# A change to a kernel

A Trainium2 kernel in raw Bass. Each change is traced through the code before it is run; then its result is given, and at the end why.

## The inputs

From the reference program:

~~~python
kernel_name = 'mk_perceiver_d1_seqx_r2_171e0f'
~~~

The reference program's inputs, by name, type and shape:

~~~text
x: float32 [16, 64, 512]
ctx_1024: float32 [16, 1601, 512]
L0_xattn_Wq: float32 [512, 512]
L0_xattn_Wk: float32 [512, 512]
L0_xattn_Wv: float32 [512, 512]
L0_xattn_Wp: float32 [512, 512]
L0_xattn_bp: float32 [512]
L0_attn_Wq: float32 [512, 512]
L0_attn_bq: float32 [512]
L0_attn_Wk: float32 [512, 512]
L0_attn_bk: float32 [512]
L0_attn_Wv: float32 [512, 512]
L0_attn_bv: float32 [512]
L0_attn_Wo: float32 [512, 512]
L0_attn_bo: float32 [512]
L0_ffn_W_fc: float32 [2048, 512]
L0_ffn_W_proj: float32 [512, 2048]
~~~

## The kernel

This version passes the check below. Parts that the changes do not touch are left out, as marked.

~~~python
import numpy as np
import concourse.bass as bass
from concourse import mybir
from contextlib import ExitStack
F32 = mybir.dt.float32
F32R = mybir.dt.float32r
ALU = mybir.AluOpType
ACT = mybir.ActivationFunctionType
AX = mybir.AxisListType
B, N, M, D = 16, 64, 1601, 512
H, DH = 16, 32
FF = 2048
P = 128
DC = D // P
MP = M + M % 2
TOK = B * N
TT = TOK // P
# ... lines 18 to 23 left out
NBLK = H * DH // P
HB = P // DH
HQ = HB * N
# ... lines 27 to 30 left out
STORED = (B - 1) * N
# ... lines 32 to 34 left out
assert PLACES % RING == 0
ACT_N = KEYS + JT // 2
DVE_N = JT - JT // 2
TREE_N = 7
# ... lines 39 to 44 stand in the diff
    return P if t < JT - 1 else JL
def place(unit):
    return unit if unit < KEYS else unit + 1
def before_in_ring(unit):
# ... lines 49 to 69 left out
def three_passes(pe, out, left, right):
    for c in range(DC):
        for n, (a, b) in enumerate(((0, 0), (1, 0), (0, 1))):
            mm = pe.matmul(out, left(a, c), right(b, c),
                           start=(c == 0 and n == 0), stop=(c == DC - 1 and n == 2))
    return mm
def reached(eng, sem, count):
    if isinstance(count, int) and count <= 0:
        return
    eng.wait_ge(sem, count)
# ... lines 80 to 84 left out
class Context:
    def __init__(self, nc, ctx):
        self.raw = ctx.enter_context(nc.sbuf_tensor("y_raw", [P, DC * MP], F32))
        self.parts = ctx.enter_context(nc.sbuf_tensor("y_parts", [P, 2, DC, MP], F32R))
        self.keep = ctx.enter_context(nc.sbuf_tensor("w_keep", [P, 2, DC, D], F32R))
        raw = self.raw
        parts = self.parts[:].rearrange("p s c m -> p s (c m)")
        self.rows = raw[:, 0:DC * TOK]
        self.w_raw = raw[:, DC * TOK:DC * TOK + DC * D].rearrange("p (c e) -> p c e", c=DC)
        self.att = parts[:, :, 0:DC * TOK].rearrange("p s (c t) -> p s c t", c=DC)
        side = BY_QUARTER[-1] + TILES_LEFT * P
        assert side + D <= MP and 2 * D <= side
        self.w_side = [self.parts[:, :, :, at:at + D] for at in (side, 0, D)]
    def outputs(self, s, q):
        return self.parts[:, s, :, BY_QUARTER[q]:BY_QUARTER[q] + tiles_of(q) * P]
    def attended(self, s, c, t):
        at = BY_QUARTER[t // TILES] + t % TILES * P
        return self.parts[:, s, c, at:at + P]
# ... lines 103 to 108 left out
class Shared:
    def __init__(self, nc, ctx, context):
        sb = lambda n, s, d=F32: ctx.enter_context(nc.sbuf_tensor(n, s, d))
        sem = lambda n: ctx.enter_context(nc.semaphore(n))
        self.wk_s, self.wv_s = context.keep, sb("wv_s", [P, 2, DC, D], F32R)
        self.k_sb = sb("k_sb", [P, 2, MK])
        self.context = context
        self.y_in = [sem(f"y_in{q}") for q in range(KC)]
        self.y_hi_ok, self.y_lo_ok = sem("y_hi_ok"), sem("y_lo_ok")
        self.q_out = sem("q_out")
def prologue(nc, x, yT, wq, wk, wv, q_dram, sh, ident, ones):
    ctx = ExitStack()
    with ctx:
        sb = lambda n, s, d=F32: ctx.enter_context(nc.sbuf_tensor(n, s, d))
        sem = lambda n: ctx.enter_context(nc.semaphore(n))
        HALF = TT // 2
# ... lines 125 to 129 left out
        xnT = sb("p_xnT", [P, DC, TOK])
# ... lines 131 to 136 left out
        x_in, wq_in = [sem("p_x_in0"), sem("p_x_in1")], sem("p_wq_in")
        w_in = [sem("p_wk_in"), sem("p_wv_in")]
        ident_ok, ln_step, root_ok, xn_ok = sem("p_ident"), sem("p_ln_step"), sem("p_root"), sem("p_xn")
        xt_ps, xt_ok, q_ps, q_ok = sem("p_xt_ps"), sem("p_xt_ok"), sem("p_q_ps"), sem("p_q_ok")
        w_hi = sem("p_w_hi")
        block = ctx.enter_context(nc.Block())
        @block.sync
        def _(sp):
            for half in range(2):
                at = slice(half * HALF * P, (half + 1) * HALF * P)
                sp.dma_start(x_rows[:, half * HALF:(half + 1) * HALF],
                             x[at].rearrange("(t p) d -> p t d", p=P)).then_inc(x_in[half], 16)
            sp.dma_start(wq_sb[:], wq.rearrange("(c p) e -> p c e", p=P)).then_inc(wq_in, 16)
            for q in range(KC):
                at, w = kchunk(q)
                sp.dma_start(y.raw[:, DC * at:DC * (at + w)], yT[0, :, DC * at:DC * (at + w)]).then_inc(sh.y_in[q], 16)
            for n, w in enumerate((wk, wv)):
                sp.dma_start(wraw[:, n], w.rearrange("(c p) e -> p c e", p=P)).then_inc(w_in[n], 16)
            for i in range(NBLK):
                sp.wait_ge(q_ok, 2 * i + 2)
                sp.dma_start(q_dram[:, i, :], qs[:, i]).then_inc(sh.q_out, 16)
        @block.gpsimd
        def _(pool):
            pool.memset(ident[:], 0.0).then_inc(ident_ok, 1)
# ... lines 161 to 166 left out
        def _(dve):
            for t in range(TT):
                if t % HALF == 0:
                    dve.wait_ge(x_in[t // HALF], 16)
# ... lines 171 to 184 left out
            dve.tensor_scalar(ve[:, 3, :], ve[:, 4, :], -0.5, 1.5, ALU.mult, ALU.add).then_inc(ln_step, 1)
# ... lines 186 to 188 left out
            for t in range(TT):
                dve.tensor_scalar(x_rows[:, t, :], x_rows[:, t, :], mv[:, t, 0:1], ve[:, 4, t:t + 1],
                                  ALU.subtract, ALU.mult).then_inc(xn_ok, 1)
            for q in range(KC):
                dve.wait_ge(sh.y_hi_ok, q + 1)
                dve.tensor_tensor(y.part(1, q), y.quarter(q), y.part(0, q).bitcast(F32),
                                  ALU.subtract).then_inc(sh.y_lo_ok, 1)
            for n, dst in enumerate((sh.wk_s, sh.wv_s)):
                dve.wait_ge(w_hi, n + 1)
                dve.tensor_tensor(dst[:, 1], wraw[:, n], dst[:, 0].bitcast(F32), ALU.subtract)
        @block.scalar
        def _(act):
            act.wait_ge(ln_step, 2 * TT + 1)
            act.activation(ve[:, 1, :], ve[:, 0, :], ACT.Sqrt).then_inc(root_ok, 1)
            for t in range(TT):
                act.wait_ge(xt_ps, t + 1)
                act.activation(xnT[:, :, t * P:(t + 1) * P],
                               ps[t % 4][:].rearrange("p (c q) -> p c q", c=DC), ACT.Copy).then_inc(xt_ok, 1)
            def weights(n):
                act.wait_ge(w_in[n], 16)
                act.activation((sh.wk_s, sh.wv_s)[n][:, 0], wraw[:, n], ACT.Copy).then_inc(w_hi, 1)
            def high(q):
                act.wait_ge(sh.y_in[q], 16)
                act.activation(y.part(0, q), y.quarter(q), ACT.Copy).then_inc(sh.y_hi_ok, 1)
# ... lines 213 to 221 left out
        def _(pe):
            pe.wait_ge(ident_ok, 2)
            for t in range(TT):
# ... lines 225 to 227 left out
                for c in range(DC):
                    mm = pe.transpose(ps[t % 4][:, c * P:(c + 1) * P], x_rows[:, t, c * P:(c + 1) * P], ident[:])
# ... lines 230 to 232 left out
            for n in range(NQ):
                i, half = n // 2, n % 2
                if n >= 4:
                    pe.wait_ge(q_ok, n - 3)
                for c in range(DC):
# ... lines 238 to 244 stand in the diff
        sem = lambda n: ctx.enter_context(nc.semaphore(n))
        y, k_sb = sh.context, sh.k_sb
        y_in, y_hi_ok, y_lo_ok = sh.y_in, sh.y_hi_ok, sh.y_lo_ok
        v_sb = sb("v_sb", [P, JT, D])
        q_sb = sb("q_sb", [P, NBLK, N])
        prob = sb("prob", [P, NBLK, JT, HQ])
        fold = sb("fold", [P, NBLK + 1, HQ])
        peak_rows = sb("peak_rows", [P, HQ])
        peak = sb("peak", [P, 2])
# ... lines 254 to 260 stand in the diff
        q_in, s_full, s_out = sem("q_in"), sem("s_full"), sem("s_out")
        tree, turn_ok, peak_ok = sem("tree"), sem("turn_ok"), sem("peak_ok")
        spread_ok, row_ok, sub_ok, exp_ok = sem("spread_ok"), sem("row_ok"), sem("sub_ok"), sem("exp_ok")
# ... lines 264 to 269 stand in the diff
        def bank(unit):
            return ring[place(unit) % RING]
        def last_bank(i):
            return ring[i] if i < RING else small_ps
# ... lines 274 to 276 left out
        def row(n):
# ... lines 278 to 288 left out
        def _(sp):
            def load(batch, q):
                at, w = kchunk(q)
                sp.dma_start(y.raw[:, DC * at:DC * (at + w)],
                             yT[bass.ds(batch, 1), :, DC * at:DC * (at + w)].rearrange("a p m -> (a p) m")
                             ).then_inc(y_in[q], 16)
            def load_q(batch):
                sp.dma_start(q_sb[:], q_dram[:, :, bass.ds(batch * N, N)]).then_inc(q_in, 16)
            def store(batch):
                sp.wait_ge(o_out, NBLK * (batch + 1))
                sp.dma_start(o_dram[:, :, bass.ds(batch * N, N)], o_sb[:]).then_inc(o_stored, 16)
            sp.wait_ge(sh.q_out, 16 * NBLK)
            load_q(0)
            with sp.Fori(0, B - 1) as b:
                for q in range(KC):
                    sp.wait_ge(y_lo_ok, KC * b + q + 1)
                    load(b + 1, q)
                sp.wait_ge(s_full, 2 * NBLK * (b + 1))
                load_q(b + 1)
                store(b)
            sp.wait_ge(y_lo_ok, KC * B)
            sp.dma_start(y.w_raw, wp.rearrange("(c p) e -> p c e", p=P)).then_inc(wp_in, 16)
            sp.wait_ge(o_stored, 16 * (B - 1))
# ... lines 312 to 317 stand in the diff
                done, at = len(PIECES) * (NBLK * b + i), SUMS * (NBLK * b + i)
                acc = fold[:, i, :]
                pool.wait_ge(turn_ok, NBLK * b + i + 1)
                pool.wait_ge(exp_ok, done + 1)
                pool.tensor_tensor(acc, prob[:, i, 0, :], prob[:, i, 1, :], ALU.add).then_inc(sum_step, 1)
                for t in range(2, JT):
# ... lines 324 to 327 left out
                    pool.tensor_tensor(acc[0:m], acc[0:m], prob[0:m, i, t, :], ALU.add).then_inc(sum_step, 1)
            with pool.Fori(0, B) as b:
# ... lines 330 to 332 left out
        def _(act):
            def key(b, i, c):
                if c == 0:
                    reached(act, s_full, 2 * NBLK * b + 2 * i - 2)
                at, w = kchunk(c)
                unit = KC * i + c
                act.wait_ge(full, UNITS * b + unit + 1)
                act.activation(k_sb[:, i % 2, at:at + w], bank(unit)[:, 0:w], ACT.Copy).then_inc(act_out, 1)
            def value(b, t):
                if t == 1:
                    reached(act, pv_ok, NBLK * b)
                act.wait_ge(full, UNITS * b + KEYS + t + 1)
                act.activation(v_sb[:, t, :], bank(KEYS + t)[:], ACT.Copy).then_inc(act_out, 1)
            def score(b, i, h):
                a, z = half_tiles(h)
                if h == 0:
                    reached(act, pv_ok, NBLK * b + i + 1 - NBLK)
                act.wait_ge(s_full, 2 * NBLK * b + 2 * i + h + 1)
                act.activation(prob[:, i, a:z, :].rearrange("p t (g q) -> p t g q", g=HB),
                               s_ps[:, :, 0:(z - a) * N].rearrange("p g (t q) -> p t g q", q=N),
                               ACT.Copy).then_inc(s_out, 1)
# ... lines 354 to 359 left out
            def high(b, q):
                act.wait_ge(y_in[q], 16 * (b + 1))
                act.wait_ge(full, UNITS * (b - 1) + KEYS + LAST_V[q] + 1)
                act.activation(y.part(0, q), y.quarter(q), ACT.Copy).then_inc(y_hi_ok, 1)
            def gather(q):
                act.wait_ge(o_back[q], 16)
                act.wait_ge(full, UNITS * (B - 1) + KEYS + LAST_V[q] + 1)
# ... lines 367 to 384 left out
            def values_phase(b, more):
# ... lines 386 to 395 left out
                else:
                    act.wait_ge(wp_in, 16)
                    act.activation(y.keep[:, 0], y.w_raw, ACT.Copy).then_inc(wp_hi, 1)
# ... lines 399 to 425 left out
            act.wait_ge(o_out, NBLK * B)
            act.activation(last_part(0), o_sb[:], ACT.Copy).then_inc(out_hi, 1)
        @block.vector
        def _(dve):
            def value(b, t):
                if t == 0:
                    reached(dve, pv_ok, NBLK * b)
                m = jtile(t)
                dve.wait_ge(full, UNITS * b + KEYS + t + 1)
                dve.tensor_copy(v_sb[0:m, t, :], bank(KEYS + t)[0:m, :]).then_inc(dve_out, 1)
            def wide(i):
                return fold[:, i::NBLK - i, :]
            def largest(b, i, h):
                at = TREE_N * (NBLK * b + i)
                if h == 0:
                    reached(dve, pv_ok, NBLK * b + i + 1 - NBLK)
                    dve.wait_ge(s_out, 2 * NBLK * b + 2 * i + 1)
                    dve.tensor_tensor(wide(i), prob[:, i, 0:2, :], prob[:, i, 2:4, :], ALU.max).then_inc(tree, 1)
                    dve.wait_ge(tree, at + 1)
                    dve.tensor_tensor(wide(i), wide(i), prob[:, i, 4:6, :], ALU.max).then_inc(tree, 1)
                    return
                dve.wait_ge(s_out, 2 * NBLK * b + 2 * i + 2)
                for n, t in enumerate((6, 8, 10)):
                    dve.wait_ge(tree, at + 2 + n)
                    dve.tensor_tensor(wide(i), wide(i), prob[:, i, t:t + 2, :], ALU.max).then_inc(tree, 1)
# ... lines 451 to 460 left out
            def subtract(b, i):
                dve.wait_ge(row_ok, NBLK * b + i + 1)
                for n in range(len(PIECES)):
                    dve.tensor_tensor(piece(i, n), piece(i, n), row(n), ALU.subtract).then_inc(sub_ok, 1)
            def output(b, i, at=small_ps, share=rec[:]):
# ... lines 466 to 468 left out
                dve.wait_ge(rec_ok, block + 1)
                if i == 0:
                    reached(dve, o_stored, 16 * b)
                dve.tensor_tensor(o_sb[:, i, :], at[:, 0:N], share, ALU.mult).then_inc(o_out, 1)
# ... lines 473 to 479 stand in the diff
                                  ALU.subtract).then_inc(y_lo_ok, 1)
            def keys_phase(b, past):
                if past:
# ... lines 483 to 487 left out
                for i in (1, 2):
                    peaks(b, i - 1)
                    largest(b, i, 0)
                    subtract(b, i - 1)
# ... lines 492 to 494 left out
            def values_phase(b, more):
# ... lines 496 to 498 left out
                subtract(b, 2)
# ... lines 500 to 506 left out
                subtract(b, 3)
                value(b, 8)
                if more:
# ... lines 510 to 516 stand in the diff
                else:
                    gather(0)
                value(b, 12)
                if more:
# ... lines 521 to 525 left out
            with dve.Fori(1, B - 1) as b:
                keys_phase(b, True)
                values_phase(b, True)
            keys_phase(B - 1, True)
            values_phase(B - 1, False)
            output(B - 1, 0, last_bank(0), q_sb[:, 0, :])
            gather(2)
            output(B - 1, 1, last_bank(1), q_sb[:, 1, :])
            output(B - 1, 2, last_bank(2), q_sb[:, 2, :])
            output(B - 1, 3, last_bank(3), q_sb[:, 3, :])
            dve.wait_ge(out_hi, len(BY_QUARTER) + 1)
            dve.tensor_tensor(last_part(1), o_sb[:], last_part(0).bitcast(F32), ALU.subtract)
        @block.tensor
        def _(pe):
            def emptied(b, unit):
# ... lines 541 to 543 left out
                if u >= KEYS and (u - KEYS) % 2 == 0:
                    reached(pe, dve_out, DVE_N * b + (u - KEYS) // 2 + 1)
                elif u >= KEYS:
                    reached(pe, act_out, ACT_N * b + KEYS + (u - KEYS) // 2 + 1)
                else:
                    reached(pe, act_out, ACT_N * b + u + 1)
            def keys(b, i, c):
# ... lines 551 to 555 left out
                three_passes(pe, bank(unit)[:, 0:w], lambda s, d: sh.wk_s[:, s, d, i * P:(i + 1) * P],
                             lambda s, d: y.parts[:, s, d, at:at + w]).then_inc(full, 1)
            def values(b, t):
                m = jtile(t)
                emptied(b, KEYS + t)
                three_passes(pe, bank(KEYS + t)[0:m, :], lambda s, d: y.parts[:, s, d, t * P:t * P + m],
                             lambda s, d: sh.wv_s[:, s, d, :]).then_inc(full, 1)
            def scores(b, i, h):
# ... lines 564 to 569 left out
                for t in range(a, z):
                    for g in range(HB):
                        rows = slice(g * DH, (g + 1) * DH)
# ... lines 573 to 577 left out
            def turn(b, i):
# ... lines 579 to 591 left out
            def weigh(b, i, at=small_ps):
                block = NBLK * b + i
                if i == 0:
                    pe.wait_ge(act_out, ACT_N * (b + 1))
                    pe.wait_ge(dve_out, DVE_N * (b + 1))
                pe.wait_ge(exp_ok, len(PIECES) * (block + 1))
                for t in range(JT):
                    m = jtile(t)
                    for g in range(HB):
                        pe.matmul(at[g * DH:(g + 1) * DH, 0:N], v_sb[0:m, t, (HB * i + g) * DH:(HB * i + g + 1) * DH],
                                  prob[0:m, i, t, g * N:(g + 1) * N], start=(t == 0), stop=(t == JT - 1))
                pe.wait_ge(sum_step, SUMS * (block + 1))
                for g in range(HB):
                    mm = pe.matmul(at[g * DH:(g + 1) * DH, N:2 * N], ones[:, 0:DH], fold[:, i, g * N:(g + 1) * N],
                                   start=True, stop=True)
                mm.then_inc(pv_ok, 1)
            def batch(b, past):
# ... lines 609 to 620 left out
                if past:
                    small_output(b - 1, 0)
                    weigh(b - 1, 1)
                keys(b, 1, 3)
                for i in (2, 3):
# ... lines 626 to 630 left out
                    turn(b, i - 2)
# ... lines 632 to 636 left out
                    if past:
                        small_rows(b, i - 2)
                        weigh(b - 1, i)
# ... lines 640 to 646 left out
                turn(b, 2)
# ... lines 648 to 651 left out
                    values(b, t)
                small_rows(b, 2)
                turn(b, 3)
                values(b, 6)
# ... lines 656 to 671 stand in the diff
        self.product, self.turn = product, turn
        self.xn = rows.rearrange("p (t d) -> p t d", t=TT)
        self.stats, self.mv, self.ve = sb("stats", [P, TT, 6]), sb("mv", [P, TT, 2]), sb("ve", [P, 5, TT])
        self.biased, self.added, self.step, self.var_ok, self.root_ok = (
# ... lines 676 to 682 stand in the diff
    def pe_turn(self, pe, tiles):
        for t in tiles:
            pe.wait_ge(self.xn_ok, t + 1)
            if t >= 4:
                pe.wait_ge(self.lo_ok, t - 3)
            for c in range(DC):
                mm = pe.transpose(self.turn[t % 4][:, c * P:(c + 1) * P], self.xn[:, t, c * P:(c + 1) * P],
                                  self.ident[:])
            mm.then_inc(self.turned, 1)
    def act_root(self, act, half):
        at = slice(half * self.HALF, (half + 1) * self.HALF)
        act.wait_ge(self.var_ok, half + 1)
        act.activation(self.ve[:, 1, at], self.ve[:, 0, at], ACT.Sqrt).then_inc(self.root_ok, 1)
    def act_high(self, act, tiles):
        for t in tiles:
            act.wait_ge(self.turned, t + 1)
            act.activation(self.xnT[:, 0, :, t * P:(t + 1) * P],
                           self.turn[t % 4].rearrange("p (c q) -> p c q", c=DC), ACT.Copy).then_inc(self.hi_ok, 1)
    def dve_low(self, dve, tiles):
        for t in tiles:
            dve.wait_ge(self.hi_ok, t + 1)
            dve.tensor_tensor(self.xnT[:, 1, :, t * P:(t + 1) * P],
                              self.turn[t % 4].rearrange("p (c q) -> p c q", c=DC),
                              self.xnT[:, 0, :, t * P:(t + 1) * P].bitcast(F32), ALU.subtract).then_inc(self.lo_ok, 1)
    def dve_add(self, dve, tiles):
# ... lines 708 to 714 stand in the diff
            self.n += 1
    def dve_norm(self, dve, half):
        mv, ve, step = self.mv, self.ve, self.step
        tiles = range(half * self.HALF, (half + 1) * self.HALF)
        at = slice(half * self.HALF, (half + 1) * self.HALF)
# ... lines 720 to 733 left out
        dve.tensor_scalar(ve[:, 3, at], ve[:, 4, at], -0.5, 1.5, ALU.mult, ALU.add).then_inc(step, 1)
        self.n += 1
        dve.wait_ge(step, self.n)
        dve.tensor_tensor(ve[:, 4, at], ve[:, 2, at], ve[:, 3, at], ALU.mult).then_inc(step, 1)
        self.n += 1
        dve.wait_ge(step, self.n)
# ... lines 740 to 746 stand in the diff
    GROUPS = [range(0, 4), range(4, 6), range(6, 8)]
    LAST_TILES = GROUPS[-1]
    BANKS = [(0, 1, 2, 3), (0, 1), (2, 3)]
    ALL = len(GROUPS) * FB
# ... lines 751 to 753 left out
    RAW, WIDE, OWN, HELD, AS, HS, HB = 3, 6, 5, 13, 2, 3, 4
# ... lines 755 to 757 left out
    HALF = OutputAndNorm.HALF
    AHEAD = 2
    EARLY = 1
    QK = 2 * NBLK * 2
    ctx = ExitStack()
    with ctx:
        sb = lambda n, s, d=F32: ctx.enter_context(nc.sbuf_tensor(n, s, d))
# ... lines 765 to 778 stand in the diff
            sa = lambda n, s, d=F32: attn.enter_context(nc.sbuf_tensor(n, s, d))
            qT, kT = sa("qT", [P, NBLK, TOK]), sa("kT", [P, NBLK, TOK])
            al_sb = sa("al_sb", [P, 4, 4 * N])
            w_qk = sa("aw_raw", [P, 2, DC, D])
# ... lines 783 to 787 left out
        bp_row, bo_row = bias_rows[:, 0:D], bias_rows[:, D:2 * D]
        w_raw, w_s = [w_qk[:, 0], w_qk[:, 1], context.w_raw], context.w_side
        v_sb = context.rows.rearrange("p (t d) -> p t d", t=TT)
        v_sw = w_qk[:].rearrange("p a c e -> p (a c) e")
        pT = context.w_raw.rearrange("p c e -> p (c e)").rearrange("p (k j b n) -> p k j b n", k=2, j=H // 2, b=2)
        att = xnT
        relu, sq = context.w_raw[:, 0:2], context.w_raw[:, 2:4]
# ... lines 795 to 801 stand in the diff
        wo_in, wo_hi, wo_lo, al_in = sem("wo_in"), sem("wo_hi"), sem("wo_lo"), sem("al_in")
        sw_in = [sem(f"sa_sw_in{n}") for n in range(TT // 2)]
        s_full, s_out, max_ok, sub_ok, exp_ok = sem("sa_s_full"), sem("sa_s_out"), sem("sa_max"), sem("sa_sub"), sem("sa_exp")
        sum_ok, rec_ok, pr_ok = sem("sa_sum"), sem("sa_rec"), sem("sa_pr")
        turned, pT_ok, pv_ok, o_hi, o_lo = (sem("sa_turned"), sem("sa_pT"), sem("sa_pv"), sem("sa_o_hi"), sem("sa_o_lo"))
        w_in = [sem(f"f_w_in{n}") for n in range(RAW)]
        w_hi, w_lo, h_full, relu_ok, sq_ok, h_hi, h_lo = (sem("f_w_hi"), sem("f_w_lo"), sem("f_h_full"), sem("f_relu"),
                                                          sem("f_sq"), sem("f_h_hi"), sem("f_h_lo"))
        y_part, y_out, spike, done, stored = (sem("f_y_part"), sem("f_y_out"), sem("f_spike"), sem("f_done"),
                                              sem("f_stored"))
        last_first = sem("f_last_first")
        block = ctx.enter_context(nc.Block())
        def att_tile(a, c, t):
            return att[:, a, c, t * P:(t + 1) * P]
        def turn_bank(t, n):
            bank = t_bank if t < 5 else wide[2 * ((t - 5) % 2) + n]
# ... lines 818 to 820 left out
        def qk_bank(u):
            return wide[u % 4] if u < 8 else t_bank if u == 9 else ring
        def v_bank(t):
            return t_bank if t == 1 else ring
# ... lines 825 to 828 left out
        def place_of(load):
            slot = load % HELD
            if slot < WIDE:
                return context.parts[:].rearrange("p s c m -> p s (c m)")[:, :, slot * 2 * D:(slot + 1) * 2 * D]
# ... lines 833 to 835 left out
            return context.keep[:].rearrange("p s c e -> p s (c e)")[:, :, at:at + 2 * D]
# ... lines 837 to 840 left out
        def _(sp):
            def swapped(pair):
                at = slice(2 * pair, 2 * pair + 2)
                sp.wait_ge(v_out, 2 * pair + 2)
# ... lines 845 to 860 stand in the diff
                swapped(pair)
            sp.wait_ge(s_full, TT)
            for n in range(LOADS):
                if n >= RAW:
                    sp.wait_ge(w_lo, n - RAW + 1)
                sp.dma_start(f_raw[:, n % RAW, :], w_ffn[n % FB]).then_inc(w_in[n % RAW], 16)
            for t in range(TT):
                sp.wait_ge(done, t + 1)
                sp.dma_start(out[t * P:(t + 1) * P, :], x_sb[:, t, :]).then_inc(stored, 16)
            sp.wait_ge(stored, 16 * TT)
        @block.gpsimd
        def _(pool):
            def subtract(t):
                k = t % CHAIN
                pool.wait_ge(max_ok, t + 1)
                pool.tensor_tensor(sc[:, k], sc[:, k], small[:, k, 0, :].unsqueeze(2).broadcast_to((P, H, N)),
                                   ALU.subtract).then_inc(sub_ok, 1)
            def divide(t):
                k = t % CHAIN
                pool.wait_ge(rec_ok, t + 1)
                pool.tensor_tensor(sc[:, k], sc[:, k], small[:, k, 2, :].unsqueeze(2).broadcast_to((P, H, N)),
# ... lines 882 to 890 stand in the diff
                pool.tensor_tensor(x_sb[:, t, :], x_sb[:, t, :], bo_row, ALU.add).then_inc(so.biased, 1)
            subtract(0)
            subtract(1)
            divide(0)
            subtract(2)
            divide(1)
            divide(2)
            subtract(3)
            divide(3)
            subtract(4)
            subtract(5)
            divide(4)
            divide(5)
            subtract(6)
            divide(6)
            subtract(7)
            divide(7)
            for n in range(LOADS):
                w = place_of(n)
                pool.wait_ge(w_hi, n + 1)
                pool.tensor_tensor(w[:, 1], f_raw[:, n % RAW, :], w[:, 0].bitcast(F32), ALU.subtract).then_inc(w_lo, 1)
        @block.scalar
        def _(act):
            def attention_weights(n):
                act.wait_ge(aw_in[n], 16)
                act.activation(w_s[n][:, 0], w_raw[n], ACT.Copy).then_inc(aw_hi, 1)
# ... lines 917 to 924 left out
            def copy(t, n):
                if n == 0:
                    reached(act, pv_ok, t - 1)
# ... lines 928 to 944 left out
                if n >= HS:
                    act.wait_ge(y_part, n - HS + 1)
                act.activation(h_s[:, n % HS, 0, 0:w], sq[:, n % AS, 0:w], ACT.Copy).then_inc(h_hi, 1)
            co.act_root(act, 0)
# ... lines 949 to 955 stand in the diff
                qk(u)
            co.act_high(act, range(HALF, TT))
            attention_weights(2)
            for u in range(4, 8):
                qk(u)
            act.wait_ge(wo_in, 16)
            act.activation(context.keep[:, 0], context.w_raw, ACT.Copy).then_inc(wo_hi, 1)
# ... lines 963 to 1010 left out
            for n in range(ALL + 1):
                if n == EARLY:
                    so.act_high(act, range(HALF, TT))
                if n < ALL:
# ... lines 1015 to 1018 left out
                    act.activation(relu[:, n % AS, 0:w], h_ps[n % HB][:, 0:w], ACT.Relu).then_inc(relu_ok, 1)
# ... lines 1020 to 1030 left out
        def _(dve):
            def attention_weights(n):
                dve.wait_ge(aw_hi, n + 1)
                dve.tensor_tensor(w_s[n][:, 1], w_raw[n], w_s[n][:, 0].bitcast(F32), ALU.subtract).then_inc(aw_lo, 1)
            def value(t):
                dve.wait_ge(v_full, t + 1)
                dve.tensor_tensor(v_sb[:, t, :], v_bank(t), bv_sb[:], ALU.add).then_inc(v_out, 1)
            def soft(t):
# ... lines 1039 to 1042 left out
                elif t == CHAIN - 1:
                    dve.wait_ge(so.biased, TT)
                dve.scalar_tensor_tensor(sc[:, k].rearrange("p (g i) n -> p g (i n)", g=4), s_ps[:, :, 0:4 * N],
                                         SCALE, al_sb[:], ALU.mult, ALU.add).then_inc(s_out, 1)
                dve.wait_ge(s_out, t + 1)
                dve.tensor_reduce(small[:, k, 0, :], sc[:, k], AX.X, ALU.max).then_inc(max_ok, 1)
            def normal(t):
                k = t % CHAIN
                dve.wait_ge(exp_ok, t + 1)
                dve.tensor_reduce(small[:, k, 1, :], sc[:, k], AX.X, ALU.add).then_inc(sum_ok, 1)
                dve.wait_ge(sum_ok, t + 1)
                dve.reciprocal(small[:, k, 2, :], small[:, k, 1, :]).then_inc(rec_ok, 1)
            def low(t):
                dve.wait_ge(o_hi, t + 1)
                for a in range(2):
                    dst = att[:, :, a::2, t * P:(t + 1) * P].rearrange("p s i (b q) -> p s b i q", b=2)
                    ins = dve.tensor_tensor(dst[:, 1], o_ps[:, a], dst[:, 0].bitcast(F32), ALU.subtract)
                ins.then_inc(o_lo, 1)
            def neuron(t, k, y, total):
                if k == 0:
                    return dve.tensor_scalar(total, y, LEVELS[0], None, ALU.is_gt)
                if k == STEPS:
                    return dve.scalar_tensor_tensor(x_sb[:, t, :], total, 1.0 / STEPS, x_sb[:, t, :],
                                                    ALU.mult, ALU.add)
                return dve.scalar_tensor_tensor(total, y, LEVELS[k], total, ALU.is_gt, ALU.add)
# ... lines 1068 to 1080 left out
            def square(n):
# ... lines 1082 to 1085 left out
                dve.scalar_tensor_tensor(sq[:, n % AS, 0:w], h_ps[n % HB][:, 0:w], 0.0, relu[:, n % AS, 0:w],
                                         ALU.max, ALU.mult).then_inc(sq_ok, 1)
            def hidden_low(n):
                w = tokens(n)[1]
                dve.wait_ge(h_hi, n + 1)
                dve.tensor_tensor(h_s[:, n % HS, 1, 0:w], sq[:, n % AS, 0:w], h_s[:, n % HS, 0, 0:w].bitcast(F32),
                                  ALU.subtract).then_inc(h_lo, 1)
            co.dve_add(dve, range(HALF))
# ... lines 1094 to 1102 stand in the diff
            attention_weights(2)
            dve.wait_ge(bv_in, 16)
            dve.wait_ge(al_in, 16)
            value(0)
# ... lines 1107 to 1110 left out
            dve.tensor_tensor(context.keep[:, 1], context.w_raw, context.keep[:, 0].bitcast(F32),
                              ALU.subtract).then_inc(wo_lo, 1)
# ... lines 1113 to 1135 left out
            so.dve_add(dve, range(0, 1))
            low(4)
            so.dve_add(dve, range(1, 2))
            normal(7)
            low(5)
            so.dve_add(dve, range(2, 3))
            low(6)
            so.dve_add(dve, range(3, 4))
# ... lines 1144 to 1183 left out
        def _(pe):
            def cross_out(tiles):
                for t in tiles:
                    if t >= 4:
                        pe.wait_ge(co.added, t - 3)
                    co.pe_product(pe, t, context.attended, context.keep)
            def qk(u):
                half, n, i = qk_unit(u)
                pe.wait_ge(aw_lo, n + 1)
                pe.wait_ge(co.lo_ok, HALF * (half + 1))
                if u < 4:
                    pe.wait_ge(co.added, HALF + u + 1)
# ... lines 1196 to 1203 left out
                three_passes(pe, qk_bank(u), lambda a, c: w_s[n][:, a, c, i * P:(i + 1) * P],
                             lambda a, c: xnT[:, a, c, half * 512:(half + 1) * 512]).then_inc(qk_full, 1)
            def value(t):
                pe.wait_ge(aw_lo, 3)
                if t < 2:
                    pe.wait_ge(co.lo_ok, TT)
# ... lines 1210 to 1215 left out
            def scores(t):
                if t % HALF == 0:
                    pe.wait_ge(qk_out, 8 * (t // HALF + 1))
                reached(pe, s_out, t)
                for i in range(4):
                    for g in range(4):
                        rows = slice(g * DH, (g + 1) * DH)
# ... lines 1223 to 1227 left out
            def transposes(t, n):
# ... lines 1229 to 1234 left out
                elif t < 7:
                    pe.wait_ge(s_out, TT)
# ... lines 1237 to 1244 left out
            def weigh(t):
                if t % 2 == 0:
                    pe.wait_ge(sw_in[t // 2], 32)
                pe.wait_ge(pT_ok, 2 * t + 2)
                reached(pe, o_lo, t)
                for pair in range(2):
                    for b in range(2):
                        for a in range(2):
                            rows, i = slice(a * N, (a + 1) * N), 2 * pair + a
                            for g in range(4):
                                v = v_sb if a == b else v_sw
                                mm = pe.matmul(o_ps[g * DH:(g + 1) * DH, a, b, pair, :],
                                               v[rows, t, (4 * i + g) * DH:(4 * i + g + 1) * DH],
                                               pT[rows, t % 2, 2 * g + pair, b, :], start=True, stop=True)
                mm.then_inc(pv_ok, 1)
            def self_out(t):
# ... lines 1261 to 1270 left out
                so.pe_product(pe, t, att_tile, context.keep)
            def hidden(n):
                at, w = tokens(n)
                pe.wait_ge(w_lo, load_of(n) + 1)
                if n >= HB:
                    pe.wait_ge(sq_ok, n - HB + 1)
                elif n >= 1:
                    pe.wait_ge(so.added, TT - HB + n + 1)
                if n == 0 or n == FB:
                    pe.wait_ge(so.lo_ok, TT if n else HALF)
                fc = place_of(load_of(n)).rearrange("p s (m c f) -> p s m c f", m=2, c=DC)
                three_passes(pe, h_ps[n % HB][:, 0:w], lambda a, c: fc[:, a, 0, c, :],
                             lambda a, c: xnT[:, a, c, at]).then_inc(h_full, 1)
            def project(n):
# ... lines 1285 to 1290 left out
                for k, bank in enumerate(BANKS[group]):
                    for m, (a, b) in enumerate(((0, 0), (1, 0), (0, 1))):
                        mm = pe.matmul(y_ps[bank], h_s[:, n % HS, a, k * P:(k + 1) * P],
                                       place_of(load_of(n))[:, b, D:2 * D],
                                       start=(f == 0 and m == 0), stop=(f == FB - 1 and m == 2))
# ... lines 1296 to 1304 stand in the diff
            for u in range(4, 8):
                qk(u)
            value(0)
            scores(0)
# ... lines 1309 to 1319 left out
            weigh(0)
# ... lines 1321 to 1324 left out
            weigh(1)
# ... lines 1326 to 1333 left out
            weigh(2)
# ... lines 1335 to 1339 left out
            weigh(3)
# ... lines 1341 to 1345 left out
            weigh(4)
# ... lines 1347 to 1349 left out
            weigh(5)
# ... lines 1351 to 1353 left out
            weigh(6)
# ... lines 1355 to 1358 left out
            weigh(7)
            self_out(5)
            so.pe_turn(pe, range(HALF))
            self_out(6)
            self_out(7)
            for n in range(ALL + AHEAD):
                if n < ALL:
                    hidden(n)
                if n == EARLY:
                    so.pe_turn(pe, range(HALF, TT))
                if n >= AHEAD:
                    project(n - AHEAD)
def perceiver(nc, x, yT, xwq, xwk, xwv, xwp, xbp, awq, abq, awk, abk, awv, abv, awo, abo, w_ffn, alibi,
              out, q_dram, o_dram):
    ctx = ExitStack()
    with ctx:
# ... lines 1375 to 1388 stand in the diff
    from concourse.bass_utils import run_bass_kernel_spmd
    y = np.zeros((B, D, MP), np.float32)
    y[:, :, :M] = np.asarray(ctx_1024).transpose(0, 2, 1)
    y = y.reshape(B, DC, P, MP).transpose(0, 2, 1, 3)
    quarters = [y[:, :, :, at:at + w].reshape(B, P, DC * w) for at, w in map(kchunk, range(KC))]
    fc = np.asarray(L0_ffn_W_fc).reshape(FF // P, P, DC, P).transpose(0, 3, 2, 1).reshape(FF // P, P, D)
# ... lines 1395 to 1398 left out
    def turn(w):
# ... lines 1400 to 1402 left out
    arrays = {
        "x": np.asarray(x).reshape(TOK, D), "yT": np.concatenate(quarters, axis=2),
        "xwq": L0_xattn_Wq, "xwk": L0_xattn_Wk, "xwv": L0_xattn_Wv, "xwp": L0_xattn_Wp, "xbp": L0_xattn_bp,
        "awq": turn(L0_attn_Wq), "abq": columns(L0_attn_bq), "awk": turn(L0_attn_Wk), "abk": columns(L0_attn_bk),
        "awv": turn(L0_attn_Wv), "abv": L0_attn_bv, "awo": turn(L0_attn_Wo), "abo": L0_attn_bo,
        "w_ffn": np.stack([fc, proj], axis=2).reshape(FF // P, P, 2 * D), "alibi": bias,
# ... lines 1409 to 1415 left out
    q_dram = nc.dram_tensor("q_scratch", (P, NBLK, TOK), F32, kind="Internal").ap()
    o_dram = nc.dram_tensor("o_scratch", (P, NBLK, STORED), F32, kind="Internal").ap()
    perceiver(nc, **given, out=out, q_dram=q_dram, o_dram=o_dram)
    result = run_bass_kernel_spmd(nc, [arrays], core_ids=[0])
    return result.results[0]["out"].reshape(B, N, D)
~~~

## The check

Each version is built for the chip and then run in the instruction-level simulator with its race detector on. The run must end, and the outputs must be finite and agree with the reference within bounds. A version can fail by a data race, a semaphore race, a deadlock, NaN or inf, wrong values, a read of memory that it has not written, or a refusal by the build. The simulator fills memory that was never written with NaN and refuses most reads of bytes that still belong to an earlier tile.

## Change 1, to the kernel above

~~~diff
--- before.py
+++ after.py
@@ -39,6 +39,7 @@
 PIECES = ((0, 4), (4, 8), (8, JT))
 SUMS = JT - 1
 LAST_V = (3, 6, 9, JT - 1)
+AHEAD_OUT = 2
 def kchunk(c):
     return c * KW, KW if c < KC - 1 else KWL
 def jtile(t):
@@ -238,7 +239,7 @@
                     mm = pe.matmul(ps[n % 4][:], wq_sb[:, c, i * P:(i + 1) * P],
                                    xnT[:, c, half * 512:half * 512 + 512], start=(c == 0), stop=(c == DC - 1))
                 mm.then_inc(q_ps, 1)
-def cross_attention(nc, yT, q_dram, o_dram, wp, sh, ident, ones):
+def cross_attention(nc, x, yT, q_dram, o_dram, wp, sh, ident, ones, s_ps):
     ctx = ExitStack()
     with ctx:
         sb = lambda n, s, d=F32: ctx.enter_context(nc.sbuf_tensor(n, s, d))
@@ -254,7 +255,6 @@
         rec = sb("rec", [P, N])
         o_sb = sb("o_sb", [P, NBLK, N])
         ring = [ctx.enter_context(nc.psum_tensor(f"ring{i}", [P, 512], F32)) for i in range(RING)]
-        s_ps = ctx.enter_context(nc.psum_tensor("s_ps", [P, HB, 512], F32))
         small_ps = ctx.enter_context(nc.psum_tensor("small_ps", [P, 512], F32))
         turned, spread = small_ps[:, 0:HQ], small_ps[:, HQ:2 * HQ]
         full, act_out, dve_out = sem("ring_full"), sem("ring_act_out"), sem("ring_dve_out")
@@ -264,6 +264,7 @@
         sum_step, pv_ok, rec_ok, o_out, o_stored = (sem("sum_step"), sem("pv_ok"), sem("rec_ok"), sem("o_out"),
                                                     sem("o_stored"))
         wp_in, out_hi, wp_hi = sem("wp_in"), sem("out_hi"), sem("wp_hi")
+        wp_lo, out_lo, x_in = sem("wp_lo"), sem("out_lo"), sem("x_early")
         o_back = [sem(f"o_back{q}") for q in range(len(BY_QUARTER))]
         o_raw = y.rows.rearrange("p (c t) -> p c t", c=DC)
         block = ctx.enter_context(nc.Block())
@@ -312,6 +313,9 @@
             for q in range(len(BY_QUARTER)):
                 at = stored(q)
                 sp.dma_start(o_raw[:, :, at], o_dram[:, :, at]).then_inc(o_back[q], 16)
+            sp.wait_ge(wp_lo, 1)
+            sp.dma_start(y.w_raw, x[0:DC * P].rearrange("(t p) d -> p t d", p=P)).then_inc(x_in, 16)
+            sp.wait_ge(x_in, 16)
         @block.gpsimd
         def _(pool):
             def totals(b, i):
@@ -473,7 +477,7 @@
             def gather(q):
                 dve.wait_ge(out_hi, q + 1)
                 dve.tensor_tensor(stored_part(1, q), o_raw[:, :, stored(q)], stored_part(0, q).bitcast(F32),
-                                  ALU.subtract)
+                                  ALU.subtract).then_inc(out_lo, 1)
             def low(b, q):
                 dve.wait_ge(y_hi_ok, KC * b + q + 1)
                 dve.tensor_tensor(y.part(1, q), y.quarter(q), y.part(0, q).bitcast(F32),
@@ -510,7 +514,8 @@
                     low(b + 1, 1)
                 else:
                     dve.wait_ge(wp_hi, 1)
-                    dve.tensor_tensor(y.keep[:, 1], y.w_raw, y.keep[:, 0].bitcast(F32), ALU.subtract)
+                    dve.tensor_tensor(y.keep[:, 1], y.w_raw, y.keep[:, 0].bitcast(F32),
+                                      ALU.subtract).then_inc(wp_lo, 1)
                 value(b, 10)
                 if more:
                     low(b + 1, 2)
@@ -656,16 +661,25 @@
                 spread_peaks(b, 3)
                 for t in range(7, JT):
                     values(b, t)
+            def out_ahead(t):
+                pe.wait_ge(wp_lo, 1)
+                pe.wait_ge(out_lo, 1)
+                pe.wait_ge(s_out, 2 * NBLK * B)
+                three_passes(pe, s_ps[:, t, :], lambda s, d: y.attended(s, d, t), lambda s, d: y.keep[:, s, d, :])
             batch(0, False)
             with pe.Fori(1, B - 1) as b:
                 batch(b, True)
             batch(B - 1, True)
+            out_ahead(0)
             small_rows(B - 1, 3)
-            for i in range(NBLK):
-                weigh(B - 1, i, last_bank(i))
+            weigh(B - 1, 0, last_bank(0))
+            weigh(B - 1, 1, last_bank(1))
+            weigh(B - 1, 2, last_bank(2))
+            weigh(B - 1, 3, last_bank(3))
+            out_ahead(1)
 class OutputAndNorm:
     HALF = TT // 2
-    def __init__(self, nc, ctx, tag, x, xnT, rows, ident, product, turn):
+    def __init__(self, nc, ctx, tag, x, xnT, rows, ident, product, turn, there=0):
         sb = lambda n, s, d=F32: ctx.enter_context(nc.sbuf_tensor(f"{tag}_{n}", s, d))
         sem = lambda n: ctx.enter_context(nc.semaphore(f"{tag}_{n}"))
         self.x, self.xnT, self.ident = x, xnT, ident
@@ -676,7 +690,7 @@
             sem("biased"), sem("added"), sem("step"), sem("var"), sem("root"))
         self.xn_ok, self.full, self.turned, self.hi_ok, self.lo_ok = (
             sem("xn_ok"), sem("full"), sem("turned"), sem("hi_ok"), sem("lo_ok"))
-        self.n = 0
+        self.n, self.there = 0, there
     def pe_product(self, pe, t, attended, w):
         three_passes(pe, self.product[t], lambda a, c: attended(a, c, t),
                      lambda a, c: w[:, a, c, :]).then_inc(self.full, 1)
@@ -708,7 +722,7 @@
         x = self.x
         for t in tiles:
             dve.wait_ge(self.biased, t + 1)
-            dve.wait_ge(self.full, t + 1)
+            reached(dve, self.full, t + 1 - self.there)
             dve.tensor_tensor(x[:, t, :], self.product[t], x[:, t, :], ALU.add).then_inc(self.added, 1)
             dve.wait_ge(self.added, t + 1)
             dve.bn_stats(self.stats[:, t, :], x[:, t, :]).then_inc(self.step, 1)
@@ -740,7 +754,7 @@
         for t in tiles:
             dve.tensor_scalar(self.xn[:, t, :], self.x[:, t, :], mv[:, t, 0:1], ve[:, 4, t:t + 1],
                               ALU.subtract, ALU.mult).then_inc(self.xn_ok, 1)
-def attention_and_feed_forward(nc, x, bp, attn_w, attn_b, wo, bo, alibi, w_ffn, context, x_sb, xnT, ident, out):
+def attention_and_feed_forward(nc, x, bp, attn_w, attn_b, wo, bo, alibi, w_ffn, context, x_sb, xnT, ident, out, s_ps):
     CHAIN = 3
     FB = FF // P
     STEPS, BETA = 5, 0.9
@@ -765,14 +779,13 @@
         sem = lambda n: ctx.enter_context(nc.semaphore(n))
         bv_sb, b_col = sb("bv_sb", [P, D]), sb("b_col", [P, 2, NBLK])
         small = sb("sa_small", [P, CHAIN, 3, H])
-        s_ps = ctx.enter_context(nc.psum_tensor("wide_banks", [P, 4, 512], F32))
         t_bank = ctx.enter_context(nc.psum_tensor("t_bank", [P, 512], F32))[:]
         o_banks = ctx.enter_context(nc.psum_tensor("o_banks", [P, 2, 512], F32))
         ring = ctx.enter_context(nc.psum_tensor("ring_bank", [P, 512], F32))[:]
         wide = [s_ps[:, n, :] for n in range(4)]
         o_bank = [o_banks[:, n, :] for n in range(2)]
         o_ps = o_banks[:, :, 0:4 * N].rearrange("p a (b i q) -> p a b i q", b=2, i=2)
-        co = OutputAndNorm(nc, ctx, "co", x_sb, xnT, context.rows, ident, wide + wide, [t_bank] + o_bank + [ring])
+        co = OutputAndNorm(nc, ctx, "co", x_sb, xnT, context.rows, ident, wide + wide, [t_bank] + o_bank + [ring], AHEAD_OUT)
         so = OutputAndNorm(nc, ctx, "so", x_sb, xnT, context.rows, ident,
                            [ring] * HALF + [t_bank, ring, t_bank, o_bank[0]], wide)
         with ExitStack() as attn:
@@ -795,7 +808,7 @@
         y_sb = context.rows.rearrange("p (t d) -> p t d", t=TT)
         acc = y_sb[:, len(GROUPS[0]):]
         y_ps, h_ps = wide, [o_bank[1], ring, t_bank, o_bank[0]]
-        x_in, bp_in, bo_in, b_in, bv_in = [sem(f"x_in{n}") for n in range(4)], sem("bp_in"), sem("bo_in"), sem("b_in"), sem("bv_in")
+        x_in, bp_in, bo_in, b_in, bv_in = [sem(f"x_in{n}") for n in range(TT // 2)], sem("bp_in"), sem("bo_in"), sem("b_in"), sem("bv_in")
         aw_in = [sem(f"aw_in{n}") for n in range(3)]
         aw_hi, aw_lo, qk_full, qk_out, v_full, v_out = (sem("aw_hi"), sem("aw_lo"), sem("qk_full"), sem("qk_out"),
                                                         sem("v_full"), sem("v_out"))
@@ -845,16 +858,18 @@
                 sp.dma_start(v_sw[0:N, at, :], v_sb[N:P, at, :]).then_inc(sw_in[pair], 16)
                 sp.dma_start(v_sw[N:P, at, :], v_sb[0:N, at, :]).then_inc(sw_in[pair], 16)
             sp.dma_start(bp_row, bp.rearrange("(a d) -> a d", a=1).broadcast_to((P, D))).then_inc(bp_in, 16)
-            for n in range(4):
+            for n in range(2, 4):
                 sp.dma_start(x_sb[:, 2 * n:2 * n + 2], x[2 * n * P:(2 * n + 2) * P].rearrange(
                     "(t p) d -> p t d", p=P)).then_inc(x_in[n], 16)
-            for n, w in enumerate(attn_w):
-                sp.dma_start(w_raw[n], w.rearrange("(c p) e -> p c e", p=P)).then_inc(aw_in[n], 16)
+            for n in range(2):
+                sp.dma_start(w_raw[n], attn_w[n].rearrange("(c p) e -> p c e", p=P)).then_inc(aw_in[n], 16)
             for n, b in enumerate(attn_b[:2]):
                 sp.dma_start(b_col[:, n, :], b).then_inc(b_in, 16)
             sp.dma_start(bv_sb[:], attn_b[2].rearrange("(a d) -> a d", a=1).broadcast_to((P, D))).then_inc(bv_in, 16)
             sp.dma_start(al_sb[:].rearrange("p g k -> p (g k)"), alibi.broadcast_to((P, H * N))).then_inc(al_in, 16)
             sp.dma_start(bo_row, bo.rearrange("(a d) -> a d", a=1).broadcast_to((P, D))).then_inc(bo_in, 16)
+            sp.wait_ge(co.biased, HALF)
+            sp.dma_start(w_raw[2], attn_w[2].rearrange("(c p) e -> p c e", p=P)).then_inc(aw_in[2], 16)
             sp.wait_ge(aw_lo, 3)
             sp.dma_start(context.w_raw, wo.rearrange("(c p) e -> p c e", p=P)).then_inc(wo_in, 16)
             for pair in range(TT // 2):
@@ -882,9 +897,10 @@
                                    ALU.mult).then_inc(pr_ok, 1)
             pool.wait_ge(bp_in, 16)
             for t in range(TT):
-                if t % 2 == 0:
+                if t in (HALF, HALF + 2):
                     pool.wait_ge(x_in[t // 2], 16)
-                pool.tensor_tensor(x_sb[:, t, :], x_sb[:, t, :], bp_row, ALU.add).then_inc(co.biased, 1)
+                row = context.w_raw[:, t, :] if t < HALF else x_sb[:, t, :]
+                pool.tensor_tensor(x_sb[:, t, :], row, bp_row, ALU.add).then_inc(co.biased, 1)
             pool.wait_ge(bo_in, 16)
             for t in range(TT):
                 pool.wait_ge(co.xn_ok, t + 1)
@@ -949,7 +965,7 @@
             attention_weights(0)
             co.act_high(act, range(HALF))
             co.act_root(act, 1)
-            act.wait_ge(co.full, TT)
+            act.wait_ge(co.full, TT - AHEAD_OUT)
             attention_weights(1)
             act.wait_ge(b_in, 32)
             for u in range(4):
@@ -1094,9 +1110,8 @@
             co.dve_norm(dve, 0)
             co.dve_add(dve, range(HALF, HALF + 1))
             attention_weights(0)
-            co.dve_add(dve, range(HALF + 1, TT - 2))
             co.dve_low(dve, range(HALF))
-            co.dve_add(dve, range(TT - 2, TT))
+            co.dve_add(dve, range(HALF + 1, TT))
             co.dve_norm(dve, 1)
             attention_weights(1)
             co.dve_low(dve, range(HALF, TT))
@@ -1296,9 +1311,9 @@
                     if n == ALL - 1 and k == 0:
                         mm.then_inc(last_first, 1)
                 mm.then_inc(y_part, 1)
-            cross_out(range(TT - 2))
+            cross_out(range(AHEAD_OUT, TT - 1))
             co.pe_turn(pe, range(HALF))
-            cross_out(range(TT - 2, TT))
+            cross_out(range(TT - 1, TT))
             for u in range(4):
                 qk(u)
             co.pe_turn(pe, range(HALF, TT))
@@ -1375,14 +1390,15 @@
         sb = lambda n, s, d=F32: ctx.enter_context(nc.sbuf_tensor(n, s, d))
         ident, ones = sb("ident", [P, P]), sb("ones", [P, P])
         context = Context(nc, ctx)
+        s_ps = ctx.enter_context(nc.psum_tensor("s_ps", [P, HB, 512], F32))
         with ExitStack() as first:
             sh = Shared(nc, first, context)
             prologue(nc, x, yT, xwq, xwk, xwv, q_dram, sh, ident, ones)
-            cross_attention(nc, yT, q_dram, o_dram, xwp, sh, ident, ones)
+            cross_attention(nc, x, yT, q_dram, o_dram, xwp, sh, ident, ones, s_ps)
         x_sb = sb("x_sb", [P, TT, D])
         xnT = sb("xnT", [P, 2, DC, TOK], F32R)
         attention_and_feed_forward(nc, x, xbp, (awq, awk, awv), (abq, abk, abv), awo, abo, alibi, w_ffn, context, x_sb,
-                                   xnT, ident, out)
+                                   xnT, ident, out, s_ps)
 def kernel(x, ctx_1024, L0_xattn_Wq, L0_xattn_Wk, L0_xattn_Wv, L0_xattn_Wp, L0_xattn_bp, L0_attn_Wq, L0_attn_bq,
            L0_attn_Wk, L0_attn_bk, L0_attn_Wv, L0_attn_bv, L0_attn_Wo, L0_attn_bo, L0_ffn_W_fc, L0_ffn_W_proj):
     import concourse.bacc as bacc
~~~

### Trace

1. The hunks, in order.
- `AHEAD_OUT = 2` is added.
- `cross_attention` takes `x` and `s_ps`; its own `s_ps` allocation goes.
- New semaphores `wp_lo`, `out_lo`, `x_in` ("x_early").
- SP, end of cross attention: after the `o_back` loads, waits `wp_lo`, loads `x[0:512]` into `y.w_raw`, waits `x_in`.
- DVE `gather` increments `out_lo`; the low part of `y.keep` increments `wp_lo`.
- PE gains `out_ahead(t)`, writing `s_ps[:, t, :]`; `out_ahead(0)` precedes `small_rows(B - 1, 3)`, `out_ahead(1)` follows the last `weigh`.
- `OutputAndNorm` gains `there`; `dve_add` waits `full >= t + 1 - there`.
- `wide_banks` is replaced by the shared `s_ps`; `co` gets `there = 2`.
- Second block, SP: only tiles 4 to 7 of `x` are loaded; `attn_w[2]` is loaded after `co.biased >= HALF`.
- Pool reads tiles 0 to 3 from `context.w_raw`.
- ACT waits `co.full >= 6`; DVE and PE orders change; `cross_out` covers tiles 2 to 7.
- `perceiver` allocates `s_ps` once.

2. PSUM space. HB = 128/32 = 4, so `s_ps` is 4 banks and now lives through the prologue. The prologue indexes `ps[t % 4]` and `ps[n % 4]`, each [P, 512] fp32, so 4 banks: 4 + 4 = 8. The allocation of `ps` is left out; only four indices are printed. The Trainium skill, page "PSUM — Partial Sum Buffer", states 8 banks per partition. Cross attention holds the same tensors as before. The second block holds 4 + 1 + 2 + 1 = 8. All three fit.

3. Early load of `x` into `y.w_raw`. The shape is [P, DC, D] = [128, 4, 512]; the source rearranged with t = 4 is [128, 4, 512]. Earlier readers of `w_raw` are ACT's copy (increments `wp_hi`) and DVE's subtract, which waits `wp_hi` and now increments `wp_lo`. `sp.wait_ge(wp_lo, 1)` covers both. `rows` is `raw[:, 0:4096]` and `w_raw` is `raw[:, 4096:6144]`, so the `o_back` loads into `o_raw` do not overlap it. `sp.wait_ge(x_in, 16)` holds SP in the block until the data has landed.

4. Can the new SP wait stall? `wp_lo` needs `wp_hi`, which needs `wp_in`; that DMA is issued earlier on SP. The `o_back` loads are issued before the wait. No cycle forms.

5. `out_ahead(0)`, inputs. `y.keep` both halves: `wp_lo >= 1`. `y.attended(s, d, 0)` lies at `BY_QUARTER[0]`: DVE `gather(0)` waits `out_hi >= 1` and is the first gather printed, so `out_lo = 1` is its increment, and both parts of quarter 0 are written. `s_ps`: `s_out >= 2 * NBLK * B` = 128 is the last ACT `score` copy out of those banks, 8 per batch over 16 batches. The write to bank 0 follows every score read.

6. Does PE, standing at `out_ahead(0)`, block what it waits for? DVE order in the last `values_phase`: `subtract(b, 3)`, `value(b, 8)`, `wp_hi` wait, `value(b, 10)`, `gather(0)`. `subtract(b, 3)` needs `row_ok` for block 3, fed by `spread_peaks(b, 3)`, which lies inside `batch` before `out_ahead(0)`. The values need `full` from `values(b, 7..12)`, also inside `batch`. ACT `gather(0)` waits `o_back[0]` and `full` up to `KEYS + LAST_V[0] + 1`. `o_back[0]` follows `o_stored >= 16 * 15`, i.e. the outputs of batch 14, weighed inside `batch(15, True)`. DVE's own `gather(0)` already stood before `value(b, 12)`, which `weigh(15, 0)` needs through `dve_out`; so `gather(0)` could never depend on a last-batch `weigh`. The one instruction newly placed behind it is `small_rows(B - 1, 3)`. Its body and ACT's order around `gather(0)` are left out. From its use beside `weigh(b - 1, i)` it frees the small bank after `spread`; no printed line makes `gather(0)` wait on it.

7. `out_ahead(1)` reads tile 1 under the same `out_lo >= 1`. It is covered if `1 // TILES == 0`. `TILES` and `BY_QUARTER` are left out. Quarter q is gathered only after values tile `LAST_V[q]` = 3, 6, 9, 12, because the outputs overwrite context columns; 8 token tiles spread over these quarters, with `TILES_LEFT` for the last, give at least two tiles in quarter 0 for any even spread. The exact value is not printed. A wait `out_lo >= 1` stays met by the first increment as `out_lo` climbs, since all increments come from DVE in order.

8. `out_ahead` carries no increment. Its products in `wide[0]`, `wide[1]` are read by `co.dve_add` in the next block with `reached` at counts −1 and 0, which emit no wait. The block boundary is what orders them. The prologue's last `dve.tensor_tensor(dst[:, 1], ...)` also has no increment and feeds PE in the next block, so the code relies on the boundary as a barrier. `s_ps` is the same tensor in both blocks, so the bytes keep their name.

9. `co.full` counts. Products for t = 2..7 give 1..6. `dve_add(t)` waits t − 1: t = 2 waits 1, t = 7 waits 6. ACT waits 6 before `attention_weights(1)`, whose `w_side[1]` at column 0 overwrites attended data: all six products are done. Tile 4 writes `wide[0]` after `co.added >= 1`; tile 7 writes `wide[3]` after `added >= 4`.

10. Deadlock test on the new orders. PE: tiles 2..6, turn 0..3, tile 7, `qk(0..3)`. Tile 6 needs `added >= 3`, turn needs `xn_ok` from `dve_norm(0)`. DVE: add 0..3, norm 0, add 4 (`full >= 3`), weights 0, low 0..3 (needs `hi_ok`, from `act_high` after turn; ACT reaches it after `attention_weights(0)`), add 5..7 (`full >= 6`, tile 7 follows the turn). ACT `act_root(1)` waits `var_ok >= 2`, which comes from norm 1. Every wait is met. Turn banks are not `wide`, so no bank collides.

11. Pool and `w_raw[2]`. Pool reads `context.w_raw[:, t, :]` for t < 4, all SBUF, writes `x_sb[:, t]` whole, and increments `co.biased`. `sp.wait_ge(co.biased, HALF)` orders the `attn_w[2]` load after the fourth read; it needs only `bp_in`, issued first. Tiles 4 and 6 wait `x_in[2]`, `x_in[3]`; tiles 5 and 7 come in the same DMAs. `x_in[0]`, `x_in[1]` are unused. The `wo` load still waits `aw_lo >= 3`.

12. Weighing. No printed line shows a fault. The riskiest new accesses are `out_ahead(1)` reading tile 1, closed by `pe.wait_ge(out_lo, 1)` when tile 1 lies in quarter 0, and the unwaited read of `wide[0]`, `wide[1]` across the block boundary. The version is expected to pass.

Verdict before the run: it passes the check (chance of passing: 72 in 100).

### Result

The version passed the check.

## Why change 1 passed

A near version read memory that it had not written, or went out of bounds:

~~~text
RuntimeError: Attempt to read data for psum tensor wide_banks (id: 12) accessed memory that's potentially conflicting with
  - s_ps (line 258, 
~~~

From that version to this one:

~~~diff
--- before.py
+++ after.py
@@ -240,5 +240,5 @@
                                    xnT[:, c, half * 512:half * 512 + 512], start=(c == 0), stop=(c == DC - 1))
                 mm.then_inc(q_ps, 1)
-def cross_attention(nc, x, yT, q_dram, o_dram, wp, sh, ident, ones):
+def cross_attention(nc, x, yT, q_dram, o_dram, wp, sh, ident, ones, s_ps):
     ctx = ExitStack()
     with ctx:
@@ -256,5 +256,4 @@
         o_sb = sb("o_sb", [P, NBLK, N])
         ring = [ctx.enter_context(nc.psum_tensor(f"ring{i}", [P, 512], F32)) for i in range(RING)]
-        s_ps = ctx.enter_context(nc.psum_tensor("s_ps", [P, HB, 512], F32))
         small_ps = ctx.enter_context(nc.psum_tensor("small_ps", [P, 512], F32))
         turned, spread = small_ps[:, 0:HQ], small_ps[:, HQ:2 * HQ]
@@ -756,5 +755,5 @@
             dve.tensor_scalar(self.xn[:, t, :], self.x[:, t, :], mv[:, t, 0:1], ve[:, 4, t:t + 1],
                               ALU.subtract, ALU.mult).then_inc(self.xn_ok, 1)
-def attention_and_feed_forward(nc, x, bp, attn_w, attn_b, wo, bo, alibi, w_ffn, context, x_sb, xnT, ident, out):
+def attention_and_feed_forward(nc, x, bp, attn_w, attn_b, wo, bo, alibi, w_ffn, context, x_sb, xnT, ident, out, s_ps):
     CHAIN = 3
     FB = FF // P
@@ -783,5 +782,4 @@
         t_bank = ctx.enter_context(nc.psum_tensor("t_bank", [P, 512], F32))[:]
         o_banks = ctx.enter_context(nc.psum_tensor("o_banks", [P, 2, 512], F32))
-        s_ps = ctx.enter_context(nc.psum_tensor("wide_banks", [P, 4, 512], F32))
         ring = ctx.enter_context(nc.psum_tensor("ring_bank", [P, 512], F32))[:]
         wide = [s_ps[:, n, :] for n in range(4)]
@@ -1393,12 +1391,13 @@
         ident, ones = sb("ident", [P, P]), sb("ones", [P, P])
         context = Context(nc, ctx)
+        s_ps = ctx.enter_context(nc.psum_tensor("s_ps", [P, HB, 512], F32))
         with ExitStack() as first:
             sh = Shared(nc, first, context)
             prologue(nc, x, yT, xwq, xwk, xwv, q_dram, sh, ident, ones)
-            cross_attention(nc, x, yT, q_dram, o_dram, xwp, sh, ident, ones)
+            cross_attention(nc, x, yT, q_dram, o_dram, xwp, sh, ident, ones, s_ps)
         x_sb = sb("x_sb", [P, TT, D])
         xnT = sb("xnT", [P, 2, DC, TOK], F32R)
         attention_and_feed_forward(nc, x, xbp, (awq, awk, awv), (abq, abk, abv), awo, abo, alibi, w_ffn, context, x_sb,
-                                   xnT, ident, out)
+                                   xnT, ident, out, s_ps)
 def kernel(x, ctx_1024, L0_xattn_Wq, L0_xattn_Wk, L0_xattn_Wv, L0_xattn_Wp, L0_xattn_bp, L0_attn_Wq, L0_attn_bq,
            L0_attn_Wk, L0_attn_bk, L0_attn_Wv, L0_attn_bv, L0_attn_Wo, L0_attn_bo, L0_ffn_W_fc, L0_ffn_W_proj):
~~~

The most fragile place is the hand-over of two products across the block boundary. `out_ahead(0)` and `out_ahead(1)` write `s_ps[:, t, :]` in `cross_attention`. In the next block `co.dve_add` reads them as `wide[0]` and `wide[1]`, and `reached(dve, self.full, t + 1 - self.there)` at counts −1 and 0 emits no wait.

The rule comes from the check and the message: most reads are refused when their bytes still belong to an earlier tensor. The line that keeps it right is `s_ps = ctx.enter_context(nc.psum_tensor("s_ps", [P, HB, 512], F32))` in `perceiver`, passed to both functions, so writer and reader use one tensor.

The near version allocated `s_ps` inside `cross_attention` and a separate `wide_banks` in the second block. No matmul writes `wide[0]` or `wide[1]` there before the first reads, because `cross_out` starts at `AHEAD_OUT`. The message says that a read of `wide_banks` conflicts with `s_ps`; the reader is likely `dve_add` for tile 0. The original kernel also had both tensors, but `cross_out(range(TT - 2))` wrote every bank under the new name first, and each read stood behind `dve.wait_ge(self.full, t + 1)`.

Whether the two tensors would share the same banks on a chip was not run.

The trace in hindsight. Step 8 decided it: one tensor `s_ps` in both blocks, which is what the near version lacked.

Step 6 holds for the calls that existed before the change. The four `weigh(B - 1, i, ...)` calls also stand behind `pe.wait_ge(out_lo, 1)`, but they already followed `gather(0)` through the `dve_out` wait of `weigh(B - 1, 0, ...)`, so only `small_rows(B - 1, 3)` is newly held.

Step 2 rested on the left-out `ps` allocation, step 6 on the body of `small_rows` and ACT's order, step 7 on a guess about `TILES`, step 8 on the block boundary.

The result settles that PSUM fits, and in the simulator that no cycle forms at `out_ahead(0)`, that the read of tile 1 in `out_ahead(1)` is ordered after its writes, and that the boundary orders the unwaited reads.

To carry over. When a raw Bass change moves a matmul into an earlier block and leaves its reader in a later one, check that the PSUM tensor is allocated outside both blocks, so that the write and the first read use the same tensor.
